# A change to a kernel

A Trainium2 kernel in raw Bass. Each change is traced through the code before it is run; then its result is given, and at the end why.

## The inputs

From the reference program:

~~~python
kernel_name = 'mk_macaron_d1_jaxref_r8_c6a4de'
~~~

The reference program's inputs, by name, type and shape:

~~~text
L0_attn_x: float32 [8, 1024, 128]
L0_attn_Wq: float32 [128, 128]
L0_attn_Wk: float32 [128, 128]
L0_attn_Wv: float32 [128, 128]
L0_attn_Wo: float32 [128, 128]
L0_attn_bo: float32 [128]
L0_ffn_Wg: float32 [8, 128, 512]
L0_ffn_Wu: float32 [8, 128, 512]
L0_ffn_Wd: float32 [8, 512, 128]
~~~

## The kernel

This version passes the check below. Parts that the changes do not touch are left out, as marked.

~~~python
from collections import defaultdict
from contextlib import ExitStack
import concourse.bass as bass
from concourse import mybir
P = 128
F32 = mybir.dt.float32
F16 = mybir.dt.float16
BF16 = mybir.dt.bfloat16
I32 = mybir.dt.int32
ALU = mybir.AluOpType
ACT = mybir.ActivationFunctionType
AX = mybir.AxisListType
LN_EPS = 1e-5
ATT_EPS = 1e-5
HEADS = 16
W_EXP = 4
MIN_EXP = 40
H_EXP = 2 * (7 + W_EXP + 1) - 15
EXP_MASK = 0x7F800000
# ... lines 20 to 25 left out
SPARE = 680
def macaron_program(nc, x_d, wq_d, wk_d, wv_d, wo_d, bo_d, wg_d, wu_d, wd_d, out_d):
    B, L, E = x_d.shape
    X, _, FF = wg_d.shape
    D = E // HEADS
    T = 512
    TT = T // P
    BB = L // T
    NB = B * BB
    SL = FF // P
    NC = X * SL
    NP = 4
# ... lines 38 to 52 stand in the diff
    seg_of = {fb: s for s, fb in enumerate(segs)}
    NS = len(segs)
    NU = NS * NC
# ... lines 56 to 66 left out
    pe_at, act_at, dve_at, pool_at, sp_at = (defaultdict(list) for _ in range(5))
    load, pair, held = defaultdict(int), {}, {}
# ... lines 69 to 78 left out
    def vector(t, kind, i, n, two=False):
        while True:
            share = room(t, n)
            if share and not (two and any(pair.get(u) == "pool" for u in share)):
                break
            t += 1
        for u, part in share.items():
            load[u] += part
            if two:
                pair[u] = "dve"
        dve_at[t].append((kind, i))
        end = max(share)
        return end + (SPARE - load[end] < 192)
# ... lines 92 to 97 left out
    def take(t, kind, i, then=None):
        while t in held or t + 1 in held or (then and room(t + 1, T + 64) is None):
            t += 1
        held[t] = held[t + 1] = (kind, i)
# ... lines 102 to 125 left out
    load.update({t: -(T + 64) for t in range(NF)})
    def first_use(x):
        return units.index((0, SL * x))
    for x in range(X):
# ... lines 130 to 136 stand in the diff
                else:
                    pool_at[t].append(("w" + w + "_lo", x))
# ... lines 139 to 155 stand in the diff
            for e in range(2, 2 * NZ - 1):
                results(ends_at[e] + LAG + 1, e)
        elif s > 1:
# ... lines 159 to 163 left out
            t = take(NU + LAG + 1, "out_T", s + 2 * NZ - 2, "resid")
        if f == 2:
            sp_at[t].append(("out", s + 2 * NZ - 2))
# ... lines 167 to 174 stand in the diff
        t = vector(t + 4 + i, "watt_lo", i, 256) - 3 - i
    sp_at[t + 7].append(("watt_turn", 0))
    def att_head(b, at):
# ... lines 178 to 211 left out
        for half in range(2):
# ... lines 213 to 215 left out
        for half in range(2):
# ... lines 217 to 268 left out
    down_in, made = defaultdict(list), 0
    for t in range(LAG, LAST):
        while made < min(NU, t - LAG + 1 - owed[t]) and not (t == made + LAG and made in starts):
            down_in[t].append(made)
            made += 1
# ... lines 274 to 281 stand in the diff
    with ExitStack() as ctx:
        def sb(name, shape, dt=F32):
            return ctx.enter_context(nc.sbuf_tensor(name, shape, dt))
        wg_hi, wg_lo = sb("wg_hi", [P, NC * P], F16), sb("wg_lo", [P, NC * P], F16)
        wu_hi, wu_lo = sb("wu_hi", [P, NC * P], F16), sb("wu_lo", [P, NC * P], F16)
        wd_hi, wd_lo = sb("wd_hi", [P, NC * P], F16), sb("wd_lo", [P, NC * P], F16)
        x_tok = sb("x_tok", [P, NB * TT, E])
# ... lines 289 to 293 left out
        raw_g, raw_u, raw_d = (arena[:, i * n_raw:(i + 1) * n_raw] for i in range(3))
# ... lines 295 to 314 left out
        xn_hi, xn_lo, xa_hi, xa_lo = xn[:, :, 0, :], xn[:, :, 1, :], xa[:, :, 0, :], xa[:, :, 1, :]
        xn_tok = sb("xn_tok", [P, 2, T])
        half_tok = sb("half_tok", [P, 4, 2, T], F16)
        stats = sb("stats", [P, 4, TT, 6])
        mean_var = sb("mean_var", [P, 4, TT, 2])
        var_eps, rstd = sb("var_eps", [P, 4, TT]), sb("rstd", [P, 4, TT])
# ... lines 321 to 327 stand in the diff
        den_all = sb("den_all", [P, HEADS * L // P])
        warm = sb("warm", [P, TT])
        scal = sb("scal", [P, 96])
        amax_part = sb("amax_part", [P, 3, 2])
        def col(i):
            return scal[:, i:i + 1]
        def cells(j, k, m=1):
            return scal[:, 13 * j + k:13 * j + k + m]
        amax_row, amax_all, pow2, scale, unscale = ([cells(j, k) for k in range(13)] for j in range(5))
        G, U, DN, Q, K, V, O = (0, 3, 6), (1, 4, 7), (2, 5, 8), 9, 10, 11, 12
# ... lines 338 to 345 left out
        psum = [ctx.enter_context(nc.psum_tensor(f"bank{i}", [P, T], F32)) for i in range(8)]
        NG, NUP = 3, 3
        gate_ps, up_ps, down_ps, misc_ps = psum[0:3], psum[3:6], psum[6], psum[7]
# ... lines 349 to 353 left out
        def sem(name):
            if name not in sems:
                sems[name] = ctx.enter_context(nc.semaphore(name))
            return sems[name]
        x_rows = x_d.rearrange("b l e -> (b l) e")
        out_rows = out_d.rearrange("b l e -> (b l) e")
        def block_rows(rows, blk):
            return rows[blk * T:(blk + 1) * T, :].rearrange("(t p) e -> p t e", p=P)
        def x_block(blk):
            return x_tok[:, blk * TT:(blk + 1) * TT, :]
        def x_flat(blk):
            return x_block(blk).rearrange("p t e -> p (t e)")
# ... lines 366 to 377 stand in the diff
        @block.sync
        def _(sp):
            def load_x(blk):
                sp.dma_start(x_block(blk), block_rows(x_rows, blk)).then_inc(sem(f"x_in{blk}"), 16)
            def turn_out(kind, i, to):
                sp.wait_ge(sem("turn"), evac[kind, i])
# ... lines 384 to 388 left out
            def load_w(w, i):
                pair = slice(i * X // NP, (i + 1) * X // NP)
                if w < 2:
                    sp.dma_start(piece(w, i).rearrange("p (x f) -> p x f", f=FF),
                                 (wg_d, wu_d)[w][pair, :, :].rearrange("x e f -> e x f")).then_inc(sem(f"w{w}_in{i}"), 16)
                else:
                    sp.dma_start(piece(w, i).rearrange("p (c e) -> p c e", e=E),
# ... lines 396 to 403 stand in the diff
            for i, src in enumerate((wq_d, wk_d, wv_d, wo_d)):
                sp.dma_start(watt_raw[i][:, :], src).then_inc(sem(f"watt_in{i}"), 16)
            sp.dma_start(bo_col, bo_d.rearrange("(e a) -> e a", a=1)).then_inc(sem("bo_in"), 16)
            for blk in range(2, NB):
                load_x(blk)
            for n in range(FIRST, LAST):
                for kind, i in sp_at[n]:
                    if kind == "T":
                        sp.wait_ge(sem("lo"), i - 1)
                        if i >= NX:
                            sp.wait_ge(sem("up"), seg_end[i - NX])
# ... lines 415 to 417 left out
                    elif kind == "att_T":
                        sp.wait_ge(sem("att_lo"), i + 1)
                        if i >= BB:
                            sp.wait_ge(sem("proj_v"), i - BB + 1)
# ... lines 422 to 424 left out
                    elif kind == "store_k":
                        sp.wait_ge(sem("phi_k"), BB * (i + 1))
                        sp.dma_start(rep_d[i, 0, :, :], ka).then_inc(sem("store_k"), 16)
                    elif kind == "store_q":
                        sp.wait_ge(sem("phi_q"), BB * (i + 1))
                        sp.dma_start(rep_d[i, 1, :, :], qa).then_inc(sem("store_q"), 16)
                    elif kind == "k_rep":
                        b, d = divmod(i, D)
                        sp.wait_ge(sem("store_k"), 16 * (b + 1))
                        if i >= NR:
                            sp.wait_ge(sem("k_v"), BB * (i - NR + 1))
                        src = rep_d[b, 0, :, :].rearrange("(h d) t -> h d t", d=D)[:, d:d + 1, :]
                        sp.dma_start(ring("k_rep", i), src.to_broadcast([HEADS, D, L])).then_inc(sem(f"k_rep{i % NR}"), 16)
# ... lines 438 to 448 left out
                    elif kind == "den_load":
                        sp.wait_ge(sem("den_store"), 16 * (i + 1))
                        if i:
                            sp.wait_ge(sem("wo"), BB * i)
                        sp.dma_start(rden, term_d[i, :, :, :].rearrange("c (h d) t -> (c h) (d t)", d=D)
                                     ).then_inc(sem("den_load"), 16)
                    elif kind == "rden_store":
                        sp.wait_ge(sem("recip"), 2 * (i + 1))
                        sp.dma_start(rden_d[i, :, :].rearrange("h (c t) -> c h t", c=D), den_all[:, :]
                                     ).then_inc(sem("rden_store"), 16)
                    elif kind == "rden_load":
                        sp.wait_ge(sem("rden_store"), 16 * (i + 1))
                        src = rden_d[i, :, :].rearrange("h (a t) -> h a t", a=1)
                        sp.dma_start(rden, src.to_broadcast([HEADS, D, L])).then_inc(sem("rden_load"), 16)
                    elif kind == "watt_turn":
                        sp.wait_ge(sem("watt_lo"), 4)
# ... lines 465 to 470 left out
                    elif kind == "out":
                        blk = segs[parts[i][0]][1]
                        if i < NE - 1:
                            sp.wait_ge(sem("resid"), 16 * (i + 1))
                            sp.dma_start(block_rows(out_rows, blk), x_block(blk)).then_inc(sem("out"), 16)
                        else:
                            for half in range(2):
                                sp.wait_ge(sem("resid_last"), half + 1)
                                sp.dma_start(block_rows(out_rows, blk)[:, cols(half, TT // 2), :],
                                             x_block(blk)[:, cols(half, TT // 2), :]).then_inc(sem("out"), 16)
            sp.wait_ge(sem("out"), 16 * (NB + 1))
        @block.tensor
        def _(pe):
            def take_turn(kind, i):
                before = turn[kind, i] - 1
                if before >= 0:
# ... lines 487 to 512 stand in the diff
                if n >= NG:
                    pe.wait_ge(sem("silu"), n - NG + 1)
                pe.matmul(bank[:, :], wg_hi[:, cols(c, P)], xn_hi[:, i, :], start=True, stop=False)
                pe.matmul(bank[:, :], wg_hi[:, cols(c, P)], xn_lo[:, i, :], start=False, stop=False)
# ... lines 517 to 522 left out
            def up(n):
# ... lines 524 to 535 left out
                pe.matmul(bank[:, :], wu_lo[:, cols(c, P)], xn_hi[:, i, :], start=False, stop=True).then_inc(sem("up"), 1)
            def down(n):
                s, c = units[n]
                i = n % NH
# ... lines 540 to 547 stand in the diff
                pe.matmul(down_ps[:, :], wd_hi[:, cols(c, P)], h_hi[:, i, :], start=first, stop=False)
                pe.matmul(down_ps[:, :], wd_hi[:, cols(c, P)], h_lo[:, i, :], start=False, stop=False)
                if s == 0 and c % SL == 0:
                    pe.wait_ge(low_of("d", c // SL), low_count("d", c // SL))
                pe.matmul(down_ps[:, :], wd_lo[:, cols(c, P)], h_hi[:, i, :], start=False, stop=last
                          ).then_inc(sem("down"), 1)
            def project(w, j):
                pe.matmul(misc_ps[:, :], watt_hi[w], xa_hi[:, j, :], start=True, stop=False)
                pe.matmul(misc_ps[:, :], watt_hi[w], xa_lo[:, j, :], start=False, stop=False)
                return pe.matmul(misc_ps[:, :], watt_lo[w], xa_hi[:, j, :], start=False, stop=True)
            def idle(k):
                for _ in range(k):
                    pe.matmul(gate_ps[0][:, 0:P], ones[:, :], ones[:, :], start=True, stop=True)
# ... lines 561 to 573 stand in the diff
                if NG <= n < NU:
                    gate_high(n)
                    gate_low(n)
# ... lines 577 to 583 left out
                for kind, i in pe_at[n]:
                    if kind == "out_T":
                        take_turn(kind, i)
                        for t in range(TT):
                            if t % 2 == 0:
                                pe.wait_ge(sem("down_evac"), i + 1 + t // 2)
                            made = pe.transpose((misc_ps, gate_ps[0])[t // 2][:, cols(t, P)], down_sb[:, cols(t, P)], ident[:, :])
# ... lines 591 to 597 stand in the diff
                        take_turn(kind, i)
                        project(1, i % BB).then_inc(sem("proj_k"), 1)
                    elif kind == "proj_q":
                        take_turn(kind, i)
# ... lines 602 to 605 left out
                    elif kind == "wo":
                        pe.wait_ge(sem("out_lo"), i // BB + 1)
                        take_turn(kind, i)
                        j = cols(i % BB)
                        pe.matmul(misc_ps[:, :], watt_hi[3], out_hi[:, j], start=True, stop=False)
                        pe.matmul(misc_ps[:, :], watt_hi[3], out_lo[:, j], start=False, stop=False)
# ... lines 612 to 634 stand in the diff
                    act.wait_ge(sem("h"), n - 2)
                act.activation(silu_sb[:, n % 3, :], gate_ps[n % NG][:, :], ACT.Silu, scale=unscale[G[group(n)]]
                               ).then_inc(sem("silu"), 1)
            def high(n):
# ... lines 639 to 641 left out
                act.activation(h_hi[:, n % NH, :], up_ps[n % NUP][:, :] if n >= NF else h_sb(n), ACT.Copy).then_inc(sem("h_hi"), 1)
            def down_evac(e):
# ... lines 644 to 647 left out
                if e < NE - 1:
                    act.activation(down_sb[:, :], down_ps[:, :], ACT.Copy, scale=out_scale[min(e // 2, NZ)]).then_inc(sem("down_evac"), 1)
                else:
                    for half in range(2):
                        act.activation(down_sb[:, cols(half, T // 2)], down_ps[:, cols(half, T // 2)], ACT.Copy,
# ... lines 653 to 665 stand in the diff
                if 0 <= n < NU:
                    silu(n)
                if 0 <= n - 1 < NU:
                    high(n - 1)
                for kind, i in act_at[n]:
                    if kind == "wg_hi":
                        weight_high("g", wg_hi, raw_g, G, i)
                    elif kind == "wu_hi":
                        weight_high("u", wu_hi, raw_u, U, i)
                    elif kind == "wd_hi":
                        weight_high("d", wd_hi, raw_d, DN, i)
# ... lines 677 to 690 stand in the diff
                    elif kind == "att_norm":
                        a, t = divmod(i, TT)
                        if t == 0:
# ... lines 694 to 697 left out
                    elif kind == "att_hi":
                        act.wait_ge(sem("att_norm"), TT * (i + 1))
                        if i >= BB:
                            act.wait_ge(sem(f"xa_T{i % BB}"), 16 * (i // BB))
                        act.activation(half_tok[:, 2 + i % 2, 0, :], xn_tok[:, 1, :], ACT.Copy).then_inc(sem("att_hi"), 1)
                    elif kind == "k_evac":
# ... lines 704 to 710 left out
                        act.activation(kl[:, cols(j)], misc_ps[:, :], ACT.Relu, scale=unscale[K]).then_inc(sem("k_evac"), 1)
                    elif kind == "q_evac":
# ... lines 713 to 718 left out
                        act.activation(ql[:, cols(j)], misc_ps[:, :], ACT.Relu, scale=unscale[Q]).then_inc(sem("q_evac"), 1)
                    elif kind == "v_evac":
# ... lines 721 to 724 left out
                        act.activation(v_T[:, cols(b % 2 * BB + j)], misc_ps[:, :], ACT.Copy).then_inc(sem("v_evac"), 1)
                    elif kind == "out_hi":
                        act.wait_ge(sem("att_out"), BB * (i // BB + 1))
                        j = cols(i % BB)
                        act.activation(out_hi[:, j], num[:, j], ACT.Copy).then_inc(sem("out_hi"), 1)
# ... lines 730 to 745 left out
                    elif kind == "watt_hi":
                        act.wait_ge(sem("watt_scale"), 1)
                        act.activation(watt_half[:, i, :], watt_raw[i][:, :], ACT.Copy, scale=scale[Q + i]
                                       ).then_inc(sem("watt_hi"), 1)
        @block.vector
        def _(dve):
            def norm_stats(blk, k, out):
# ... lines 753 to 758 stand in the diff
                    made = dve.bn_aggr(mean_var[:, k, t, :], stats[:, k, t, :])
                made.then_inc(sem(out), 1)
# ... lines 761 to 788 stand in the diff
                dve.reciprocal(cells(3, k, m), cells(4, k, m)).then_inc(sem(out), 1)
            def weight_scale(i):
# ... lines 791 to 802 stand in the diff
                dve.wait_ge(sem(f"w{w}_hi"), x + 1)
                dve.scalar_tensor_tensor(lo[:, cols(x, FF)], raw[:, cols(x, FF)], scale[of[(x >= 2) + (x >= 4)]], hi[:, cols(x, FF)],
                                         ALU.mult, ALU.subtract).then_inc(low_of(w, x), 1)
            def h(n):
# ... lines 807 to 810 left out
                elif n == N_ALL:
                    dve.wait_ge(sem("h_scales"), 1)
                if NHF <= n < NF:
                    dve.wait_ge(sem("h_lo_first"), n - NHF + 1)
                dve.scalar_tensor_tensor(up_ps[n % NUP][:, :] if n >= NF else h_sb(n), silu_sb[:, n % 3, :],
                                         (h_scale if n >= N_ALL else h_first)[group(n)],
                                         up_ps[n % NUP][:, :],
                                         ALU.mult, ALU.mult).then_inc(sem("h"), 1)
# ... lines 819 to 824 left out
                    dve.wait_ge(sem("turn_out"), 16 * (P // Q32) * (evac[kind, i] - 1))
                dve.transpose(turn_sb[:, :], down_sb[:, :]).then_inc(sem("turn"), 1)
            chain = {"scale": 0}
# ... lines 828 to 847 stand in the diff
                if NF <= n - 1 < NU:
                    low(n - 1)
# ... lines 850 to 869 stand in the diff
                        dve.wait_ge(sem("out_scale"), NZ + 1)
                        dve.reciprocal(out_rec, out_scale[NZ]).then_inc(sem("out_rec"), 1)
                        dve.wait_ge(sem("out_rec"), 1)
                        for z in range(NZ):
                            made = dve.tensor_scalar(h_scale[z], out_scale[z], out_rec, h_first[z], ALU.mult, ALU.mult)
# ... lines 875 to 881 stand in the diff
                        if f == 1:
                            dve.wait_ge(sem(f"x_in{blk}"), 16)
                        else:
                            dve.wait_ge(sem("att_resid"), 16 * (blk + 1))
# ... lines 886 to 894 left out
                    elif kind == "resid":
                        for half in range(2):
                            x, bank = x_flat(segs[-1][1])[:, cols(half, T // 2)], (misc_ps, gate_ps[0])[half]
                            dve.wait_ge(sem("out_T"), half + 1)
                            dve.tensor_tensor(x, bank[:, cols(half, T // 2)], x, ALU.add).then_inc(sem("resid_last"), 1)
# ... lines 900 to 931 left out
                    elif kind == "den":
                        b, half = divmod(i, 2)
# ... lines 934 to 936 left out
                        dve.tensor_reduce(den_all[:, cols(half, P // 2)], rden.rearrange("p (d t) -> p t d", d=D)[:, cols(half, P // 2), :],
                                          AX.X, ALU.add).then_inc(sem("den"), 1)
                    elif kind == "recip":
                        b, half = divmod(i, 2)
                        dve.wait_ge(sem("den_eps"), b + 1)
                        dve.reciprocal(den_all[:, cols(half, P // 2)], den_all[:, cols(half, P // 2)]).then_inc(sem("recip"), 1)
                    elif kind == "watt_max":
                        for j in (2 * i, 2 * i + 1):
# ... lines 945 to 960 stand in the diff
                        dve.wait_ge(sem("watt_scale"), 1)
                        dve.tensor_tensor(out_unscale, unscale[V], unscale[O], ALU.mult).then_inc(sem("out_unscale"), 1)
                    elif kind == "watt_lo":
                        dve.wait_ge(sem("watt_hi"), i + 1)
                        dve.scalar_tensor_tensor(watt_half[:, 4 + i, :], watt_raw[i][:, :], scale[Q + i], watt_half[:, i, :],
                                                 ALU.mult, ALU.subtract).then_inc(sem("watt_lo"), 1)
        @block.gpsimd
        def _(pool):
            def row_scale(k, of, i):
                pool.wait_ge(sem(of + "mean_var"), i + 1)
                pool.tensor_scalar(var_eps[:, k, :], mean_var[:, k, :, 1], LN_EPS, None, ALU.add).then_inc(sem("pool_step"), 1)
                pool.tensor_scalar(shift[:, k, :], mean_var[:, k, :, 0], -1.0, None, ALU.mult)
                chain["step"] += 1
                pool.wait_ge(sem("pool_step"), chain["step"])
                pool.tensor_tensor(rstd[:, k, :], var_eps[:, k, :], minus_half[:, :], ALU.pow).then_inc(sem("pool_step"), 1)
                chain["step"] += 1
                pool.wait_ge(sem("pool_step"), chain["step"])
                pool.tensor_tensor(shift[:, k, :], shift[:, k, :], rstd[:, k, :], ALU.mult).then_inc(sem(of + "shift"), 1)
            chain = {"step": 0}
            def weight_low(w, hi, lo, raw, x):
                pool.wait_ge(sem(f"w{w}_scaled"), low_count(w, x))
                pool.tensor_tensor(lo[:, cols(x, FF)], raw[:, cols(x, FF)], hi[:, cols(x, FF)], ALU.subtract
                                   ).then_inc(low_of(w, x), 1)
            def low(n):
                pool.wait_ge(sem("h_hi"), n + 1)
                if n >= NH:
# ... lines 987 to 1008 stand in the diff
                for kind, i in pool_at[n]:
                    if kind == "wg_lo":
                        weight_low("g", wg_hi, wg_lo, raw_g, i)
# ... lines 1012 to 1015 left out
                    elif kind == "resid":
                        blk = segs[parts[i][0]][1]
                        pool.wait_ge(sem("turn_out"), 16 * (P // Q32) * evac["down", i])
                        if i:
# ... lines 1020 to 1025 stand in the diff
                        row_scale(2 + i % 2, "att_", i)
                    elif kind == "lo":
                        pool.wait_ge(sem("hi"), i - 1)
                        pool.tensor_tensor(half_tok[:, i % 2, 1, :], xn_tok[:, 0, :], half_tok[:, i % 2, 0, :], ALU.subtract
                                           ).then_inc(sem("lo"), 1)
                    elif kind == "att_lo":
                        pool.wait_ge(sem("att_hi"), i + 1)
                        pool.tensor_tensor(half_tok[:, 2 + i % 2, 1, :], xn_tok[:, 1, :], half_tok[:, 2 + i % 2, 0, :],
                                           ALU.subtract).then_inc(sem("att_lo"), 1)
# ... lines 1035 to 1040 left out
                    elif kind == "out_lo":
                        for j in range(BB):
                            pool.wait_ge(sem("out_hi"), BB * i + j + 1)
                            made = pool.tensor_tensor(out_lo[:, cols(j)], num[:, cols(j)], out_hi[:, cols(j)], ALU.subtract)
                        made.then_inc(sem("out_lo"), 1)
                    elif kind == "q_z":
# ... lines 1047 to 1049 left out
                        pool.tensor_tensor(ql[:, cols(j)], qa[:, cols(j)], kl[:, cols(j)], ALU.mult).then_inc(sem("q_z"), 1)
# ... lines 1051 to 1101 left out
~~~

## The check

Each version is built for the chip and then run in the instruction-level simulator with its race detector on. The run must end, and the outputs must be finite and agree with the reference within bounds. A version can fail by a data race, a semaphore race, a deadlock, NaN or inf, wrong values, a read of memory that it has not written, or a refusal by the build. The simulator fills memory that was never written with NaN and refuses most reads of bytes that still belong to an earlier tile.

## Change 1, to the kernel above

~~~diff
--- before.py
+++ after.py
@@ -38,15 +38,16 @@
     CUTS = (0, NC // NP, 2 * NC // NP, NC)
     NZ = len(CUTS) - 1
     assert E == P and BB == 2 and FF % P == 0 and L % T == 0 and X % NP == 0
-    MAXIMA = [(-1, "w_diag", 1), (1, "w_scale", 1), (4, "w_max", (0, 1)), (5, "w_max", (1, 1)),
-              (6, "w_max", (2, 1)), (7, "w_diag", 2), (11, "w_scale", 2), (16, "w_max", (0, 2)),
+    MAXIMA = [(-1, "w_max", (2, 0)), (1, "w_scale", 2), (3, "stats", 1), (3, "aggr", 1), (4, "norm_second", 1),
+              (5, "w_max", (0, 1)), (6, "xn_lo", 1), (7, "w_max", (1, 1)), (8, "w_max", (2, 1)),
+              (11, "w_scale", 3), (16, "w_max", (0, 2)),
               (17, "w_max", (0, 3)), (18, "w_max", (1, 2)), (19, "w_max", (1, 3)), (20, "w_max", (2, 2)),
-              (21, "w_max", (2, 3)), (21, "w_diag", 3), (25, "w_scale", 3), (40, "h_scales", 0)]
-    WARM = (22, 4, 9)
-    SPREADS = [(1, 1), (10, 2), (25, 3)]
-    LATE = {("g", 1): 0, ("u", 1): 1, ("d", 0): 2, ("d", 1): 6, ("g", 2): 12, ("u", 2): 13, ("g", 3): 14, ("u", 3): 15, ("d", 2): 17}
+              (21, "w_max", (2, 3)), (21, "w_rows", 4), (25, "w_scale", 4), (40, "h_scales", 0)]
+    WARM = (13, 2, 3)
+    SPREADS = [(1, "spread", 2), (5, "norm_T", 1), (10, "spread", 3), (25, "spread", 4)]
+    LATE = {("g", 1): -1, ("u", 1): 0, ("d", 0): 2, ("d", 1): 6, ("g", 2): 12, ("u", 2): 13, ("g", 3): 14, ("u", 3): 15, ("d", 2): 17}
     VECTOR_LOW = {(w, x): SL * x + (16 if x >= 4 else 8) + v for w, v in (("g", -5), ("u", -4), ("d", 1)) for x in range(4 - (w == "d"), X)}
-    VECTOR_LOW.update({("g", 2): 13, ("d", 2): 18, ("d", 0): 2})
+    VECTOR_LOW.update({("g", 2): 13, ("d", 2): 18, ("d", 0): 2, ("u", 1): 1})
     order = [(1, 0), (1, 1), (1, 2), (1, 3), (2, 0), (1, 4), (2, 1), (1, 5), (2, 2), (1, 6), (1, 7)]
     order += [(2, b) for b in range(3, B)]
     segs = [(f, b * BB + j) for f, b in order for j in range(BB)]
@@ -130,7 +131,8 @@
         for w, lead in (("g", -6), ("u", -5), ("d", 0)):
             t = LATE.get((w, x), max(first_use(x) + lead, 0))
             if x or w == "d":
-                act_at[t].append(("w" + w + "_hi", x))
+                if (w, x) != ("g", 1):
+                    act_at[t].append(("w" + w + "_hi", x))
                 if (w, x) in VECTOR_LOW:
                     dve_at[VECTOR_LOW[w, x]].append(("w" + w + "_lo", x))
                     load[VECTOR_LOW[w, x]] += SPARE
@@ -139,17 +141,15 @@
     for t, kind, i in MAXIMA:
         dve_at[t].append((kind, i))
         load[t] += SPARE
-    for t, i in SPREADS:
-        held[t - 1] = held[t] = ("spread", i)
-        pe_at[t].append(("spread", i))
+    for t, kind, i in SPREADS:
+        held[t - 1] = held[t] = (kind, i)
+        pe_at[t].append((kind, i))
+    pool_at[3].append(("rstd_second", 1))
+    act_at[6].append(("xn_hi", 1))
     def blocks_of(b):
         return range(b * BB, (b + 1) * BB)
     for s, (f, blk) in enumerate(segs):
         if s == 1:
-            pe_at[1].append(("norm_T", 1))
-            act_at[1].append(("xn_hi", 1))
-            dve_at[1].append(("xn_lo", 1))
-            load[1] += T + 64
             normed[""] = NF
             for e in range(2):
                 results(ends_at[e] + LAG + 1, e)
@@ -167,8 +167,6 @@
     t = NF - 10
     for i in range(2):
         t = vector(t + 3, "watt_max", i, SPARE)
-    for i in range(2):
-        t = vector(t + 1, "watt_diag", i, SPARE)
     t = take(t + 1, "watt_spread", 0, "watt_scale")
     for i in range(4):
         act_at[t + 3 + i].append(("watt_hi", i))
@@ -274,8 +272,8 @@
     assert made == NU
     consumer = {"out_T": "resid", "proj_k": "k_evac", "proj_q": "q_evac",
                 "proj_v": "v_evac", "wo": "wo_evac",
-                "watt_spread": "watt_scale", "spread": "w_scale"}
-    turns = [("spread", 0)]
+                "watt_spread": "watt_scale", "spread": "w_scale", "norm_T": "lo_first"}
+    turns = [("spread", 0), ("spread", 1)]
     turns += [held[t] for t in sorted(held) if held.get(t - 1) != held[t]]
     turn = {use: i for i, use in enumerate(turns)}
     evac = {(kind, i): n + 1 for n, (_, kind, i) in enumerate(sorted(evacs))}
@@ -321,7 +319,7 @@
         shift = sb("shift", [P, 4, TT])
         minus_half = sb("minus_half", [P, TT])
         ident, ones = sb("ident", [P, P]), sb("ones", [P, P])
-        ones_half, max_diag = sb("ones_half", [P, P], BF16), sb("max_diag", [P, 4, P], BF16)
+        ident_half = sb("ident_half", [P, P], BF16)
         watt_raw = [sb(f"w{w}_raw", [P, P]) for w in "qkvo"]
         watt_half, watt_turned = sb("watt_half", [P, 8, P], F16), sb("watt_turned", [P, 8, P], F16)
         watt_hi, watt_lo = ([watt_turned[:, 4 * z + i, :] for i in range(4)] for z in range(2))
@@ -366,12 +364,14 @@
         def cols(j, n=T):
             return slice(j * n, (j + 1) * n)
         def by_vector(w, x):
-            return x == 0 and w != "d" or (w, x) in VECTOR_LOW
+            return (w, x) == ("u", 0) or (w, x) in VECTOR_LOW
         def low_of(w, x):
             return sem(f"w{w}_lo" if by_vector(w, x) else f"w{w}_lo_pool")
         def low_count(w, x):
             return sum(by_vector(w, y) == by_vector(w, x) for y in range(x + 1))
-        SPREAD = [(0, 2), (2, 1), (3, 3), (6, 3)]
+        SPREAD = [(0, 1), (1, 1), (2, 1), (3, 3), (6, 3)]
+        def top_half(j):
+            return amax_row[j].bitcast(BF16)[:, 1:2].to_broadcast([P, P])
         def added(r):
             return 16 * (r // D * (D - 1) + r % D)
         block = ctx.enter_context(nc.Block())
@@ -396,8 +396,9 @@
                                  wd_d[pair, :, :].rearrange("x (j p) e -> p (x j) e", p=P)).then_inc(sem(f"w{w}_in{i}"), 16)
             for w in range(2):
                 load_w(w, 0)
+            sp.wait_ge(sem("x_in0"), 16)
+            load_w(2, 0)
             load_x(1)
-            load_w(2, 0)
             for i in range(1, NP):
                 for w in range(3):
                     load_w(w, i)
@@ -487,26 +488,43 @@
                     was, k = turns[before]
                     pe.wait_ge(sem(consumer[was]), k + 1)
             def spread(i):
-                pe.wait_ge(sem("w_diag"), i + 1)
+                k, m = SPREAD[i]
+                if i == 4:
+                    pe.wait_ge(sem("w_row"), 1)
+                else:
+                    pe.wait_ge(sem("w_max"), (1, 2, 3, 6)[i])
                 take_turn("spread", i)
-                m = SPREAD[i][1]
-                pe.matmul(misc_ps[:, 0:m * P], ones_half[:, :], max_diag[:, 0:m, :].rearrange("p m q -> p (m q)"),
-                          start=True, stop=True).then_inc(sem("spread"), 1)
-            def norm_T(s):
-                if s:
-                    pe.wait_ge(sem("lo_first"), 1)
-                    pe.wait_ge(sem("norm_second"), 1)
-                else:
-                    pe.wait_ge(sem("norm"), TT)
+                for j in range(m):
+                    made = pe.matmul(misc_ps[:, cols(j, P)], top_half(k + j), ident_half[:, :], start=True, stop=True)
+                made.then_inc(sem("spread"), 1)
+            def norm_T_first():
                 for t in range(TT):
+                    pe.wait_ge(sem("norm_first"), t + 1)
                     made = pe.transpose(down_ps[:, cols(t, P)], xn_tok[:, 0, cols(t, P)], ident[:, :])
+                    if t % 2:
+                        made.then_inc(sem("norm_T"), 1)
+            def norm_T_second():
+                pe.wait_ge(sem("norm_second"), 1)
+                take_turn("norm_T", 1)
+                for t in range(TT):
+                    made = pe.transpose(misc_ps[:, cols(t, P)], xn_tok[:, 0, cols(t, P)], ident[:, :])
                 made.then_inc(sem("norm_T"), 1)
+            def gates_first():
+                for n in range(NG):
+                    if n == 0:
+                        pe.wait_ge(sem("xn_hi"), 1)
+                        pe.wait_ge(sem("wg_first"), 1)
+                    elif n == NG - 1:
+                        pe.wait_ge(sem("wg_hi"), 1)
+                    pe.matmul(gate_ps[n][:, :], wg_hi[:, cols(n, P)], xn_hi[:, 0, :], start=True, stop=False)
+                spread(1)
+                pe.wait_ge(sem("lo_first"), 1)
+                for n in range(NG):
+                    pe.matmul(gate_ps[n][:, :], wg_hi[:, cols(n, P)], xn_lo[:, 0, :], start=False, stop=False)
             def gate_high(n):
                 s, c = units[n]
                 i, bank = s % NX, gate_ps[n % NG]
-                if n == 0:
-                    pe.wait_ge(sem("lo_first"), 1)
-                elif c == 0:
+                if c == 0:
                     pe.wait_ge(sem("lo_first"), 2) if s == 1 else pe.wait_ge(sem(f"xn_T{i}"), 16 * (s // NX))
                 if s == 0 and c % SL == 0:
                     pe.wait_ge(sem("wg_hi"), c // SL + 1)
@@ -540,8 +558,6 @@
                 pe.wait_ge(sem("h_lo"), n - NF + 1) if n >= NF else pe.wait_ge(sem("h_lo_first"), n + 1)
                 if s == 0 and c % SL == 0:
                     pe.wait_ge(sem("wd_hi"), c // SL + 1)
-                if n == 0:
-                    pe.wait_ge(sem("lo_first"), 2)
                 if n and n in starts:
                     pe.wait_ge(sem("down_evac"), starts.index(n))
                 first, last = n in starts, n + 1 in ends_at
@@ -561,13 +577,11 @@
             pe.wait_ge(sem("pool_half"), 1)
             idle(WARM[0])
             pe.wait_ge(sem("pool_const"), 1)
-            pe.wait_ge(sem("pool_ones"), 1)
-            norm_T(0)
+            spread(0)
             idle(WARM[1])
-            spread(0)
+            norm_T_first()
             idle(WARM[2])
-            for n in range(NG):
-                gate_high(n)
+            gates_first()
             for n in range(NG):
                 gate_low(n)
             for n in range(FIRST, LAST):
@@ -591,7 +605,7 @@
                             if t % 2:
                                 made.then_inc(sem("out_T"), 1)
                     elif kind == "norm_T":
-                        norm_T(i)
+                        norm_T_second()
                     elif kind == "proj_k":
                         pe.wait_ge(sem(f"xa_T{i % BB}"), 16 * (i // BB + 1))
                         pe.wait_ge(sem("watt_turned"), 16)
@@ -612,23 +626,29 @@
                         pe.matmul(misc_ps[:, :], watt_lo[3], out_hi[:, j], start=False, stop=True
                                   ).then_inc(sem("wo"), 1)
                     elif kind == "watt_spread":
-                        pe.wait_ge(sem("watt_diag"), 2)
+                        pe.wait_ge(sem("watt_row"), 4)
                         take_turn(kind, i)
-                        pe.matmul(misc_ps[:, :], ones_half[:, :], max_diag.rearrange("p m q -> p (m q)"),
-                                  start=True, stop=True).then_inc(sem("watt_spread"), 1)
+                        for j in range(4):
+                            made = pe.matmul(misc_ps[:, cols(j, P)], top_half(Q + j), ident_half[:, :], start=True, stop=True)
+                        made.then_inc(sem("watt_spread"), 1)
         @block.scalar
         def _(act):
             def norm(blk, t, k, out):
                 act.activation(xn_tok[:, k // 2, cols(t, P)], x_tok[:, blk * TT + t, :], ACT.Identity,
                                bias=shift[:, k, t:t + 1], scale=rstd[:, k, t:t + 1]).then_inc(sem(out), 1)
-            def weight_high(w, hi, raw, of, x):
+            def high_half(w, hi, raw, of, x):
                 z = (x >= 2) + (x >= 4)
-                act.wait_ge(sem("w_scale"), z + 1 + (w == "d" or z > 0))
+                act.wait_ge(sem("w_scale"), 3 + z if z else "gud".index(w) + 1)
                 act.activation(hi[:, cols(x, FF)], raw[:, cols(x, FF)], ACT.Copy, scale=scale[of[z]]
                                ).then_inc(sem(f"w{w}_hi"), 1)
+            def scaled(w, raw, of, x):
+                z = (x >= 2) + (x >= 4)
+                act.activation(raw[:, cols(x, FF)], raw[:, cols(x, FF)], ACT.Copy, scale=scale[of[z]]
+                               ).then_inc(sem(f"w{w}_scaled"), 1)
+            def weight_high(w, hi, raw, of, x):
+                high_half(w, hi, raw, of, x)
                 if not by_vector(w, x):
-                    act.activation(raw[:, cols(x, FF)], raw[:, cols(x, FF)], ACT.Copy, scale=scale[of[z]]
-                                   ).then_inc(sem(f"w{w}_scaled"), 1)
+                    scaled(w, raw, of, x)
             def silu(n):
                 act.wait_ge(sem("gate"), n + 1)
                 if n >= 3:
@@ -653,13 +673,19 @@
                                        scale=out_scale[NZ]).then_inc(sem("down_evac"), 1)
             act.wait_ge(sem("pool_half"), 1)
             act.activation(warm[:, :], minus_half[:, :], ACT.Silu)
-            act.wait_ge(sem("shift"), 1)
-            for t in range(TT):
-                norm(0, t, 0, "norm")
-            act.wait_ge(sem("norm_T"), 1)
-            act.activation(xn_hi[:, 0, :], down_ps[:, :], ACT.Copy).then_inc(sem("xn_hi"), 1)
-            weight_high("g", wg_hi, raw_g, G, 0)
+            for half in range(2):
+                j = cols(half, T // 2)
+                act.wait_ge(sem("norm_T"), half + 1)
+                made = act.activation(xn_hi[:, 0, j], down_ps[:, j], ACT.Copy)
+            made.then_inc(sem("xn_hi"), 1)
+            act.wait_ge(sem("w_scale"), 1)
+            for half in range(2):
+                j = cols(half, FF // 2)
+                act.activation(wg_hi[:, j], raw_g[:, j], ACT.Copy, scale=scale[G[0]]).then_inc(sem(("wg_first", "wg_hi")[half]), 1)
+            scaled("g", raw_g, G, 0)
+            high_half("g", wg_hi, raw_g, G, 1)
             weight_high("u", wu_hi, raw_u, U, 0)
+            scaled("g", raw_g, G, 1)
             for n in range(FIRST, LAST):
                 if n - LAG in ends_at:
                     down_evac(ends_at.index(n - LAG))
@@ -677,14 +703,14 @@
                     elif kind == "norm":
                         k, t = divmod(i, TT)
                         if t == 0:
-                            act.wait_ge(sem("shift"), k + 1)
-                            act.wait_ge(sem("lo"), k - 2) if k > 2 else act.wait_ge(sem("norm_T"), k)
+                            act.wait_ge(sem("shift"), k - 1)
+                            act.wait_ge(sem("lo"), k - 2) if k > 2 else act.wait_ge(sem("norm_T"), 3)
                         norm(segs[k][1], t, k % 2, "norm")
                     elif kind == "xn_hi":
-                        act.wait_ge(sem("norm_T"), i + 1)
-                        act.activation(xn_hi[:, i, :], down_ps[:, :], ACT.Copy).then_inc(sem("xn_hi"), 1)
+                        act.wait_ge(sem("norm_T"), 3)
+                        act.activation(xn_hi[:, i, :], misc_ps[:, :], ACT.Copy).then_inc(sem("xn_hi"), 1)
                     elif kind == "hi":
-                        act.wait_ge(sem("norm"), TT * i)
+                        act.wait_ge(sem("norm"), TT * (i - 1))
                         if i >= 4:
                             act.wait_ge(sem(f"xn_T{i % NX}"), 16 * ((i - 2) // NX))
                         act.activation(half_tok[:, i % 2, 0, :], xn_tok[:, 0, :], ACT.Copy).then_inc(sem("hi"), 1)
@@ -753,6 +779,9 @@
                 for t in range(TT):
                     made = dve.bn_stats(stats[:, k, t, :], x_tok[:, blk * TT + t, :])
                 made.then_inc(sem(out), 1)
+            def norm_tile(blk, k, t):
+                return dve.tensor_scalar(xn_tok[:, 0, cols(t, P)], x_tok[:, blk * TT + t, :], mean_var[:, k, t, 0:1],
+                                         rstd[:, k, t:t + 1], ALU.subtract, ALU.mult)
             def norm_aggr(k, done, value, out):
                 dve.wait_ge(sem(done), value)
                 for t in range(TT):
@@ -761,28 +790,21 @@
             def piece_max(w, i, to):
                 dve.wait_ge(sem(f"w{w}_in{i}"), 16)
                 dve.tensor_reduce(to, piece(w, i), AX.X, ALU.max, apply_absolute_value=True).then_inc(sem("w_max"), 1)
-            def diagonal(i):
+            def row_maxima(i):
                 k, m = SPREAD[i]
-                dve.wait_ge(sem("w_max"), (2, 3, 6, 12)[i])
-                if i > 2:
-                    dve.tensor_reduce(cells(0, k, m), amax_part[:, :, :], AX.X, ALU.max).then_inc(sem("w_row"), 1)
-                    dve.wait_ge(sem("w_row"), i - 2)
-                if i:
-                    dve.wait_ge(sem("spread"), i)
-                for j in range(k, k + m):
-                    made = dve.tensor_scalar(pow2[j].bitcast(I32), amax_row[j].bitcast(I32), EXP_MASK, None, ALU.bitwise_and)
-                made.then_inc(sem("pow2_row"), 1)
-                dve.wait_ge(sem("pow2_row"), i + 1)
-                for j in range(m):
-                    made = dve.tensor_scalar(max_diag[:, j, :], ident[:, :], pow2[k + j], None, ALU.mult)
-                made.then_inc(sem("w_diag"), 1)
+                dve.wait_ge(sem("w_max"), 12)
+                dve.tensor_reduce(cells(0, k, m), amax_part[:, :, :], AX.X, ALU.max).then_inc(sem("w_row"), 1)
             def take_scale(k, m, out):
                 made = dve.tensor_reduce(cells(1, k, m), misc_ps[:, 0:m * P].rearrange("p (m q) -> p m q", q=P), AX.X, ALU.max)
                 made.then_inc(sem("scale_step"), 1)
                 chain["scale"] += 1
                 dve.wait_ge(sem("scale_step"), chain["scale"])
+                dve.tensor_scalar(cells(2, k, m).bitcast(I32), cells(1, k, m).bitcast(I32), EXP_MASK, None, ALU.bitwise_and
+                                  ).then_inc(sem("scale_step"), 1)
+                chain["scale"] += 1
+                dve.wait_ge(sem("scale_step"), chain["scale"])
                 for j in range(k, k + m):
-                    made = dve.tensor_scalar(unscale[j], amax_all[j], 2.0 ** -MIN_EXP, 2.0 ** -W_EXP, ALU.max, ALU.mult)
+                    made = dve.tensor_scalar(unscale[j], pow2[j], 2.0 ** -MIN_EXP, 2.0 ** -W_EXP, ALU.max, ALU.mult)
                 made.then_inc(sem("scale_step"), 1)
                 chain["scale"] += 1
                 dve.wait_ge(sem("scale_step"), chain["scale"])
@@ -791,12 +813,12 @@
                 dve.wait_ge(sem("spread"), i + 1)
                 take_scale(*SPREAD[i], "w_scale")
             def group_scales(z):
-                dve.wait_ge(sem("w_scale"), 1 + z + (z > 0))
+                dve.wait_ge(sem("w_scale"), 3 + z if z else 2)
                 dve.tensor_scalar(h_first[z], scale[G[z]], 2.0 ** -H_EXP, None, ALU.mult)
                 dve.tensor_scalar(gu_unscale[z], unscale[G[z]], unscale[U[z]], 0.5 * 2.0 ** H_EXP, ALU.mult, ALU.mult
                                   ).then_inc(sem("h_first"), 1)
             def group_out(z):
-                dve.wait_ge(sem("w_scale"), 2 + z)
+                dve.wait_ge(sem("w_scale"), 3 + z)
                 dve.wait_ge(sem("h_first"), z + 1)
                 dve.tensor_scalar(out_scale[z], gu_unscale[z], unscale[DN[z]], None, ALU.mult).then_inc(sem("out_scale"), 1)
             def weight_low(w, hi, lo, raw, of, x):
@@ -828,20 +850,19 @@
             dve.wait_ge(sem("x_in0"), 16)
             norm_stats(0, 0, "stats")
             norm_aggr(0, "stats", 1, "mean_var")
-            for w in range(2):
-                piece_max(w, 0, amax_row[w])
-            dve.wait_ge(sem("pool_const"), 1)
-            diagonal(0)
-            dve.wait_ge(sem("x_in1"), 16)
-            norm_stats(1, 1, "stats")
-            norm_aggr(1, "stats", 2, "mean_var")
+            dve.wait_ge(sem("mean_var"), 1)
+            dve.tensor_scalar(var_eps[:, 0, :], mean_var[:, 0, :, 1], LN_EPS, None, ALU.add).then_inc(sem("var_first"), 1)
+            piece_max(0, 0, amax_row[G[0]])
+            dve.wait_ge(sem("rstd_first"), 1)
+            for t in range(TT):
+                norm_tile(0, 0, t).then_inc(sem("norm_first"), 1)
+            weight_scale(0)
+            piece_max(1, 0, amax_row[U[0]])
             dve.wait_ge(sem("xn_hi"), 1)
             dve.tensor_tensor(xn_lo[:, 0, :], down_ps[:, :], xn_hi[:, 0, :], ALU.subtract).then_inc(sem("lo_first"), 1)
-            weight_scale(0)
+            weight_scale(1)
             group_scales(0)
-            weight_low("g", wg_hi, wg_lo, raw_g, G, 0)
             weight_low("u", wu_hi, wu_lo, raw_u, U, 0)
-            piece_max(2, 0, amax_row[DN[0]])
             for n in range(FIRST, LAST):
                 if 0 <= n < NU:
                     h(n)
@@ -850,20 +871,26 @@
                 for kind, i in dve_at[n]:
                     if kind == "w_max":
                         w, j = i
-                        piece_max(w, j, amax_row[3 + w] if j == 1 else amax_part[:, w, j - 2:j - 1])
+                        piece_max(w, j, amax_row[3 * j + w] if j < 2 else amax_part[:, w, j - 2:j - 1])
                     elif kind == "wg_lo":
                         weight_low("g", wg_hi, wg_lo, raw_g, G, i)
                     elif kind == "wu_lo":
                         weight_low("u", wu_hi, wu_lo, raw_u, U, i)
                     elif kind == "wd_lo":
                         weight_low("d", wd_hi, wd_lo, raw_d, DN, i)
-                    elif kind == "w_diag":
-                        diagonal(i)
+                    elif kind == "w_rows":
+                        row_maxima(i)
                     elif kind == "w_scale":
                         weight_scale(i)
-                        if i > 1:
-                            group_scales(i - 1)
-                        group_out(i - 1)
+                        if i > 2:
+                            group_scales(i - 2)
+                        group_out(i - 2)
+                    elif kind == "norm_second":
+                        dve.wait_ge(sem("rstd_second"), 1)
+                        dve.wait_ge(sem("norm_T"), 2)
+                        for t in range(TT):
+                            made = norm_tile(1, 1, t)
+                        made.then_inc(sem("norm_second"), 1)
                     elif kind == "h_scales":
                         dve.wait_ge(sem("out_scale"), NZ)
                         dve.tensor_reduce(out_scale[NZ], scal[:, 74:74 + NZ], AX.X, ALU.max).then_inc(sem("out_scale"), 1)
@@ -875,7 +902,7 @@
                         made.then_inc(sem("h_scales"), 1)
                     elif kind == "xn_lo":
                         dve.wait_ge(sem("xn_hi"), i + 1)
-                        dve.tensor_tensor(xn_lo[:, i, :], down_ps[:, :], xn_hi[:, i, :], ALU.subtract
+                        dve.tensor_tensor(xn_lo[:, i, :], misc_ps[:, :], xn_hi[:, i, :], ALU.subtract
                                           ).then_inc(sem("lo_first"), 1)
                     elif kind == "stats":
                         f, blk = segs[i]
@@ -945,16 +972,6 @@
                             dve.wait_ge(sem(f"watt_in{j}"), 16)
                             dve.tensor_reduce(amax_row[Q + j], watt_raw[j][:, :], AX.X, ALU.max, apply_absolute_value=True
                                               ).then_inc(sem("watt_row"), 1)
-                    elif kind == "watt_diag":
-                        if i == 0:
-                            dve.wait_ge(sem("watt_row"), 4)
-                            dve.tensor_scalar(cells(2, Q, 4).bitcast(I32), cells(0, Q, 4).bitcast(I32), EXP_MASK, None,
-                                              ALU.bitwise_and).then_inc(sem("watt_pow2"), 1)
-                            dve.wait_ge(sem("spread"), 4)
-                        dve.wait_ge(sem("watt_pow2"), 1)
-                        for j in (2 * i, 2 * i + 1):
-                            made = dve.tensor_scalar(max_diag[:, j, :], ident[:, :], pow2[Q + j], None, ALU.mult)
-                        made.then_inc(sem("watt_diag"), 1)
                     elif kind == "watt_scale":
                         dve.wait_ge(sem("watt_spread"), 1)
                         take_scale(Q, 4, "watt_scale")
@@ -987,22 +1004,19 @@
                     pool.wait_ge(sem("down"), n - NH + 1)
                 pool.tensor_tensor(h_lo[:, n % NH, :], h_sb(n), h_hi[:, n % NH, :], ALU.subtract).then_inc(sem("h_lo_first"), 1)
             pool.memset(ident[:, :], 0.0).then_inc(sem("pool_zero"), 1)
+            pool.memset(ident_half[:, :], 0.0).then_inc(sem("pool_zero"), 1)
             pool.memset(ones[:, :], 1.0)
-            pool.memset(ones_half[:, :], 1.0).then_inc(sem("pool_ones"), 1)
             pool.memset(att_eps, ATT_EPS)
             pool.memset(minus_half[:, :], -0.5).then_inc(sem("pool_half"), 1)
-            pool.wait_ge(sem("pool_zero"), 1)
-            pool.affine_select(out=ident[:, :], in_=ident[:, :], compare_op=ALU.not_equal, fill=1.0,
-                               base=0, pattern=[[-1, P]], channel_multiplier=1).then_inc(sem("pool_const"), 1)
+            pool.wait_ge(sem("pool_zero"), 2)
+            for eye in (ident, ident_half):
+                made = pool.affine_select(out=eye[:, :], in_=eye[:, :], compare_op=ALU.not_equal, fill=1.0,
+                                          base=0, pattern=[[-1, P]], channel_multiplier=1)
+            made.then_inc(sem("pool_const"), 1)
             pool.wait_ge(sem("pool_half"), 1)
-            row_scale(0, "", 0)
-            row_scale(1, "", 1)
-            pool.wait_ge(sem("norm_T"), 1)
-            pool.wait_ge(sem("shift"), 2)
-            for t in range(TT):
-                made = pool.tensor_scalar(xn_tok[:, 0, cols(t, P)], x_tok[:, TT + t, :], rstd[:, 1, t:t + 1],
-                                          shift[:, 1, t:t + 1], ALU.mult, ALU.add)
-            made.then_inc(sem("norm_second"), 1)
+            pool.wait_ge(sem("var_first"), 1)
+            pool.tensor_tensor(rstd[:, 0, :], var_eps[:, 0, :], minus_half[:, :], ALU.pow).then_inc(sem("rstd_first"), 1)
+            weight_low("g", wg_hi, wg_lo, raw_g, 0)
             for n in range(FIRST, LAST):
                 if 0 <= n - 1 < NF:
                     low(n - 1)
@@ -1020,6 +1034,11 @@
                             pool.wait_ge(sem("resid"), 16 * i)
                         pool.dma_start(x_block(blk), turn_d[i, :, :].rearrange("(t p) e -> p t e", p=P), accum_op=ALU.add
                                        ).then_inc(sem("resid"), 16)
+                    elif kind == "rstd_second":
+                        pool.wait_ge(sem("mean_var"), 2)
+                        pool.tensor_scalar(var_eps[:, 1, :], mean_var[:, 1, :, 1], LN_EPS, None, ALU.add).then_inc(sem("var_second"), 1)
+                        pool.wait_ge(sem("var_second"), 1)
+                        pool.tensor_tensor(rstd[:, 1, :], var_eps[:, 1, :], minus_half[:, :], ALU.pow).then_inc(sem("rstd_second"), 1)
                     elif kind == "rstd":
                         row_scale(i % 2, "", i)
                     elif kind == "att_rstd":
~~~

### Trace

1. Hunks in order.
- MAXIMA, WARM, SPREADS, LATE and VECTOR_LOW are retimed. `("u", 1)` lows move to the vector engine, and segment 1's statistics move to ticks 3 to 6.
- `wg_hi` 1 leaves `act_at`. The `norm_T` use joins the `misc_ps` turns, and two spreads precede the loop.
- `ones_half`/`max_diag` become `ident_half` with `top_half` (stride-0 bf16 view of `scal`). SPREAD has five entries.
- SP issues `load_w(2, 0)` after `x_in0`.
- PE: `spread`, `norm_T_first` (`down_ps`), `norm_T_second` (`misc_ps`), `gates_first`; down(0) loses its `lo_first` 2 wait.
- ACT: `xn_hi` is made in two halves from `down_ps`, `wg_hi` in two halves, and the `shift`/`norm` counts drop by one.
- DVE: `norm_tile`, an exponent mask inside `take_scale`, new preamble. Pool: `ident_half`, `rstd_first`, `rstd_second`, low of g0.

2. Sizes. `SL * x + 16` for x = 4 should be the first use of chunk 4·SL. With X = 8 and cuts at NC/4 and NC/2, two segments give 2·4·SL = 8·SL; 4·SL + 16 equals it for SL = 4. So FF = 512, NC = 32 and each weight half is 256 columns.

3. `top_half(j)`: `amax_row[j].bitcast(BF16)[:, 1:2]` is the high half of the fp32 cell, 2-byte aligned, broadcast to 128 stationary columns. out[m, n] = sum over k of amax[k]·ident[k, n] = amax[n] truncated. Truncation keeps the exponent, and the mask now follows the maximum, so the power of two is unchanged. Four products at columns 0, 128, 256, 384 each start afresh on disjoint columns, so cleared bits harm nothing.

4. Spread counts. `w_max` rises by g0 (1), u0 (2), d0 at tick -1 (3), then ticks 5, 7, 8 (4, 5, 6). Waits `(1, 2, 3, 6)[i]` match. Spread 4 waits `w_row` 1 after `w_max` 12. `w_scale` reaches 1, 2, 3, 4, 5, and ACT's `3 + z if z else "gud".index(w) + 1` gives 1, 2, 3, 4, 5. `group_out(0)` needs 3 and runs after the third scale. These agree.

5. `misc_ps` turns: spread 0, spread 1, spread 2 (ticks 0/1), norm_T 1 (4/5), spread 3 (9/10), spread 4 (24/25). norm_T waits `w_scale` 3. Spread 3 waits `consumer` `lo_first` 2, issued by DVE after it waited for `xn_hi` 2, so both readers are finished.

6. Could the preamble deadlock? DVE issues g0's maximum, waits `rstd_first`, makes four tiles and waits `spread` 1. Before `rstd_first` Pool needs only `pool_zero`, `pool_half` and `var_first`. PE does spread(0) on `w_max` 1, then the transposes. ACT makes `xn_hi`, then the g halves on `w_scale` 1. PE runs three high products, then spread(1) on `w_max` 2 and `w_scale` 1; DVE meanwhile makes u0's maximum and `xn_lo`, then scale 1. ACT's u0 follows, then `scaled` g1. Every wait has an earlier producer and no cycle appears.

7. Weight halves: unit 0 reads columns 0:128 and unit 1 128:256 after `wg_first`; unit 2 reads 256:384 after `pe.wait_ge(sem("wg_hi"), 1)`. Pool's g0 low waits `wg_scaled` 1 and g1's waits 2, matching `low_count`. The in-place scaling of `raw_g` comes after g0's maximum, through `w_scale` 1.

8. Now `norm_T_first`. PE runs, for t = 0..3, `pe.wait_ge(sem("norm_first"), t + 1)`, then a transpose into `down_ps[:, cols(t, P)]`, with `if t % 2: made.then_inc(sem("norm_T"), 1)`. `norm_T` is 1 after columns 0:256 and 2 after 256:512. ACT runs `act.wait_ge(sem("norm_T"), half + 1)` and `act.activation(xn_hi[:, 0, j], down_ps[:, j], ACT.Copy)`. For half 0 it reads `down_ps[:, 0:256]` once `norm_T` is 1.

9. Is that read ordered against transposes t = 2 and t = 3? They write columns 256:384 and 384:512, gated only by `norm_first` 3 and 4 from DVE. DVE waits for nothing from ACT between its tiles, and PE waits for nothing from ACT. The other direction has `norm_T` 1 only, which precedes both transposes. Nothing orders them.

10. Do disjoint columns save it? `down_ps` is `psum[6]`, [128, 512] fp32, 2048 bytes per partition: exactly one bank. The Trainium skill's PSUM page says a TensorE write and a ScalarE access on one bank and quadrant at once raise a collision even at disjoint columns, with no hardware arbitration. Both accesses cover all 128 partitions, so all four quadrants clash. The kernel's output tail puts its halves in different banks, `(misc_ps, gate_ps[0])[t // 2]`; here there is one bank.

11. Can they overlap in time? PE follows DVE tile by tile, each tile being one 128-column op, while ACT's copy of 256 columns takes roughly 186 + 0.833·256 ≈ 400 ns by the activation formula. Transpose 2 becomes ready one DVE op after tile 1. ACT's earlier warm-up activation needs only `pool_half`, so ACT is probably already waiting. Overlap is the designed behaviour.

12. Remaining places. DVE's `xn_lo` waits `xn_hi` 1 (the second half), so it does not share the bank with ACT. Down(0) without `lo_first` 2 is covered by `lo_first` 1 in `gates_first`, since segment 1 now uses `misc_ps`. `norm_second` waits `norm_T` 2 before overwriting `xn_tok`. Segment 2's norm waits `norm_T` 3. `shift` k - 1 and `norm` TT·(i - 1) fit the removed segments. `pool_zero` 2 covers both identity memsets. The middle of the `aggr` branch is left out, so its arguments are unseen.

13. Weighing: scales, counts, turns and data ordering close. The unclosed place is the split evacuation of `down_ps`: ACT's half-0 read against PE's transposes 2 and 3 in bank 6, with no wait between. It occurs in the preamble, ahead of any output. The forecast is a PSUM bank conflict; the residual doubt is whether the check faults accesses to disjoint columns.

Verdict before the run: it fails with a data race (chance of passing: 17 in 100).

### Result

The version failed with a data race.

~~~text
PsumBankConflict: PSUM bank conflict (core 0): Activation READ(bank6) and the earlier PE WRITE(bank6) both use PSUM bank 6, partitions 0-31, and nothing orders them: the earlier instruction is PE instruction #20 and engine Activation is only synchronized with PE instructions through #18.
Prior Instruction I-1023 :  PE Matmult wait:S[norm_first]>=4 out=[dt.float32@bank6_set+384:[[512, 128], [1, 128]]] in=[dt.float32@ident_set:[[128, 128], [1, 128]], dt.float32@xn_tok_set+384:[[1024, 128], [1, 128]]] start_tensor_calc=True stop_tensor_calc=True is_transpose=True tile_size=(128, 128) tile_position=(0, 0)  update:S[norm_T]++1
Current Instruction I-13770 : ACT Activation wait:S[norm_T]>=1 out=[dt.float16@xn_set:[[2048, 128], [1, 256]]] in=[dt.float32@bank6_set:[[512, 128], [1, 256]], 0, 1, 0] func=ActivationFunctionType.Copy 
~~~

## Trying a fix

Steps 8 to 10 found this fault. ACT reads `bank6` after `norm_T` 1, known only through PE #18. PE #20, the transpose behind `norm_first` 4 at column 384, writes that bank unordered. A repair must give the second half another bank, free until `lo_first` 1: `up_ps[2]`.

~~~diff
--- before.py
+++ after.py
@@ -501,5 +501,5 @@
                 for t in range(TT):
                     pe.wait_ge(sem("norm_first"), t + 1)
-                    made = pe.transpose(down_ps[:, cols(t, P)], xn_tok[:, 0, cols(t, P)], ident[:, :])
+                    made = pe.transpose((down_ps, up_ps[2])[t // 2][:, cols(t, P)], xn_tok[:, 0, cols(t, P)], ident[:, :])
                     if t % 2:
                         made.then_inc(sem("norm_T"), 1)
@@ -677,5 +677,5 @@
                 j = cols(half, T // 2)
                 act.wait_ge(sem("norm_T"), half + 1)
-                made = act.activation(xn_hi[:, 0, j], down_ps[:, j], ACT.Copy)
+                made = act.activation(xn_hi[:, 0, j], (down_ps, up_ps[2])[half][:, j], ACT.Copy)
             made.then_inc(sem("xn_hi"), 1)
             act.wait_ge(sem("w_scale"), 1)
@@ -860,5 +860,8 @@
             piece_max(1, 0, amax_row[U[0]])
             dve.wait_ge(sem("xn_hi"), 1)
-            dve.tensor_tensor(xn_lo[:, 0, :], down_ps[:, :], xn_hi[:, 0, :], ALU.subtract).then_inc(sem("lo_first"), 1)
+            for half in range(2):
+                j = cols(half, T // 2)
+                made = dve.tensor_tensor(xn_lo[:, 0, j], (down_ps, up_ps[2])[half][:, j], xn_hi[:, 0, j], ALU.subtract)
+            made.then_inc(sem("lo_first"), 1)
             weight_scale(1)
             group_scales(0)
~~~

Transposes 2 and 3 now write bank 5 while ACT reads bank 6, and ACT reads bank 5 only after `norm_T` 2. DVE reads both banks after `xn_hi` 1, and PE waits for `lo_first` 1 before the loop issues its products. No count changes. The borrowed bank is safe if the left-out code makes no earlier use of it, which is likely. A second fault elsewhere in this large change remains the main risk. Chance of passing: 84 in 100.

The patched version failed with a data race.

~~~text
RaceCondition: Single-core race (core 0)
WRITE(arena) without proper synchronization with prior op READ(arena) which is Activation instruction #4, but this WRITE is only synchronized with Activation instructions through #0.
Prior Instruction I-13774 : ACT Activation wait:S[w_scale]>=1 out=[dt.float16@wg_hi_set:[[4096, 128], [1, 256]]] in=[dt.float32@arena_set:[[17408, 128], [1, 256]], 0, dt.float32@scal_set+39:[[96, 128], [1, 1]], 0] func=ActivationFunctionType.Copy  update:S[wg_first]++1
Current Instruction I-13776 : ACT Activation out=[dt.float32@arena_set:[[17408, 128], [1, 512]]] in=[dt.float32@arena_set:[[17408, 128], [1, 512]], 0, dt.float32@scal_set+39:[[96, 128], [1, 1]], 0] func=ActivationFunctionType.Copy  update:S[wg_scaled]++1
~~~

### A second try, on top of the first

The bank conflict is gone, and a fault that it hid now shows. The message names two ACT instructions. #4 is the first half of `wg_hi`, which reads columns 0:256 of `raw_g` in `arena` and raises `wg_first`. The later `scaled("g", raw_g, G, 0)` overwrites columns 0:512 in place, while ACT is synchronized with itself only through #0. The change split the high copy, so the read no longer has the 512-column pattern of the write that follows, as it has inside `weight_high`. A repair can make ACT wait for its own reads: `wg_hi` 1 comes with the second half and covers both. `scaled("g", raw_g, G, 1)` is also parted from its read, by the copy for `wu_hi`, so it takes `wg_hi` 2.

~~~diff
--- before.py
+++ after.py
@@ -683,7 +683,9 @@
                 j = cols(half, FF // 2)
                 act.activation(wg_hi[:, j], raw_g[:, j], ACT.Copy, scale=scale[G[0]]).then_inc(sem(("wg_first", "wg_hi")[half]), 1)
+            act.wait_ge(sem("wg_hi"), 1)
             scaled("g", raw_g, G, 0)
             high_half("g", wg_hi, raw_g, G, 1)
             weight_high("u", wu_hi, raw_u, U, 0)
+            act.wait_ge(sem("wg_hi"), 2)
             scaled("g", raw_g, G, 1)
             for n in range(FIRST, LAST):
~~~

Each wait is on an increment that an earlier ACT instruction has already issued, so no deadlock can come of it, and no count changes. `wg_hi` 1 orders both half reads before the overwrite, and `wg_hi` 2 orders the read of g1. The scaling inside `weight_high` keeps the adjacent form that passed before the change. The remaining risk is another same-engine hazard or a tick placement resting on left-out lines. Chance of passing: 80 in 100.

The patched version passed the check.

The run confirms both patches together; the patched version was not run on a chip. They cure the faults: the half evacuation stays, in two banks, and ACT waits for its own half reads. The wait for `wg_hi` 2 was not tested alone; it may be more order than needed, since read and write there share one 512-column pattern. That a chip would meet the second race is not shown by any run. That `up_ps[2]` has no earlier use was a guess at left-out lines. The first try says that a repair must give the second half another bank; that is too strong, since ACT could also wait for `norm_T` 2 before its first read, which would give up the early start of the half evacuation.

## Why change 1 failed

Two rules decide the case. The first comes from the message and the Trainium skill's PSUM page: accesses of two engines that nothing orders conflict by bank and quadrant, even at disjoint columns. Before the change, `norm_T(0)` raised its semaphore once, after all four transposes, and one activation then read the whole bank.

A chip would be harmed if the two accesses overlap: the page reports a collision error and wrong read data.

The second rule comes from the second message: queue order on one engine did not satisfy the check for an in-place write over bytes that an earlier instruction of that engine read. A wait on that read's own completion supplies the order. Before the change, `weight_high` copied and then scaled the same columns in adjacent instructions, and that form passed without a wait. Which feature of that form the check accepts, the adjacency or the equal pattern, no run shows.

The trace in hindsight. The forecast was right. Steps 8 to 10 decided it. Step 1 is false in "the `shift`/`norm` counts drop by one": `shift` goes from k + 1 to k - 1, a drop of 2, and the `norm` wait goes from TT·i to TT·(i - 1), a drop of 4. Step 12 treats both counts correctly. Step 2 assumes X = 8; the second message bears it out, with 4096 columns of `wg_hi` for NC = 32 and 512 columns for FF. Step 11's overlap in time is an estimate, not run. The result settles the doubt in step 13: the check does fault disjoint columns of one bank. Step 13 also says that data ordering closes elsewhere, which the second run refutes. Step 7 ordered the in-place scaling of `raw_g` after the maximum, but not after ACT's own half reads. The patched version adds that order.

To carry over. When the evacuation of a PSUM tile is split so that reading starts after part of the writes, check that the remaining writes go to another bank or another quadrant, or are ordered against the read by a wait; unordered accesses to disjoint columns of one bank and quadrant still conflict. When a copy is split in the same way, check also the later in-place write over its source, on the same engine too.
